# A change to a kernel

A Trainium2 kernel in Tile for eight cores. Each change is traced through the code before it is run; then its result is given, and at the end why.

## The inputs

From the reference program:

~~~python
kernel_name = 'mk_cond_resid_d2_seqx_r4_114e7a'
~~~

The reference program's inputs, by name, type and shape, before any split over the cores:

~~~text
x: bfloat16 [2, 1024, 256]
cond_1024: bfloat16 [2, 256]
mask_Bx1x1xS_ff0: bfloat16 [2, 1, 1, 1024]
L0_cond_Wx: bfloat16 [256, 1024]
L0_cond_Wh: bfloat16 [256, 1024]
L0_cond_b: bfloat16 [1024]
L1_cond_c_attn_w: bfloat16 [256, 768]
L1_cond_c_attn_b: bfloat16 [768]
L1_cond_c_proj_w: bfloat16 [256, 256]
L1_cond_c_proj_b: bfloat16 [256]
L1_cond_uk_w: bfloat16 [256, 256]
L1_cond_uk_b: bfloat16 [256]
L1_cond_uv_w: bfloat16 [256, 256]
L1_cond_uv_b: bfloat16 [256]
~~~

## The kernel

This version passes the check below. Lines that stand in the diff are not repeated here, as marked.

~~~python
from concourse import mybir, bass
from concourse.masks import make_identity
F32 = mybir.dt.float32
BF16 = mybir.dt.bfloat16
ACT = mybir.ActivationFunctionType
ALU = mybir.AluOpType
AX = mybir.AxisListType
L = 8
W = 18
NS = 128 // L
NJ = NS + 1
# ... lines 12 to 17 stand in the diff
    return {}
def kernel(tc, ins, outs):
    nc = tc.nc
    out = outs[0]
    pid = nc.partition_id()
    with tc.sbuf_pool(name="const", bufs=1) as const, tc.sbuf_pool(name="work", bufs=3) as work, tc.psum_pool(name="mi", bufs=2) as mi:
        x = ins["x"]
        xown = const.tile([128, 2, 256], BF16, name="xown")
        xpre = const.tile([PRE, 2, 256], BF16, name="xpre")
        wx = const.tile([128, 2, 1024], BF16, name="wx")
        wh = const.tile([128, 2, 1024], BF16, name="wh")
        rows8 = const.tile([8, 128], BF16, name="rows8")
        cond = const.tile([2, 256], BF16, name="cond")
# ... lines 31 to 44 stand in the diff
        make_identity(nc, ident[:])
        tab = const.tile([128, 2, 8], F32, name="tab")
        nc.vector.memset(tab[:, 0], 1e30)
        nc.vector.memset(tab[:, 1], 0.0)
        nc.vector.memset(tab[:, 0, 0:1], -100.0)
        nc.vector.memset(tab[:, 1, 0:1], 1.0)
        sel = const.tile([128, 2], F32, name="sel")
        nc.vector.tensor_copy(sel[:], tab[:, :, bass.ds(pid, 1)].rearrange("p a o -> p (a o)"))
        xT = const.tile([128, 2, 2, WIN], BF16, name="xT")
        condT = const.tile([128, 2, 2], BF16, name="condT")
        cond2T = const.tile([128, 2, 2], BF16, name="cond2T")
        bias = const.tile([128, 4, 2], F32, name="bias")
        xp = const.tile([128, 8, 2, WIN], BF16, name="xp")
        with tc.psum_pool(name="tp", bufs=1) as tp, tc.psum_pool(name="xps", bufs=4) as xps:
            wm = mi.tile([128, 512], F32, name="wm", tag="mi")
            for _ in range(4):
                nc.tensor.matmul(wm[:], lhsT=ones[:, 0:128], rhs=ones[:], start=True, stop=True)
            for k in range(2):
                p1 = tp.tile([128, 2, WIN], BF16, name=f"p1{k}")
                for b in range(2):
                    nc.tensor.transpose(p1[:, b, :PRE], xpre[:, b, k * 128:(k + 1) * 128], ident[:PRE, :PRE])
                for b in range(2):
                    nc.tensor.transpose(p1[:, b, PRE:], xown[:, b, k * 128:(k + 1) * 128], ident[:])
                if k == 0:
                    nc.vector.tensor_copy(xT[:, k], p1[:])
                else:
                    nc.scalar.copy(xT[:, k], p1[:])
            p2 = mi.tile([128, 8], BF16, name="p2", tag="mi")
            nc.tensor.transpose(p2[:], rows8[:], ident[:8, :8])
            for q in range(4):
                c = GCOL[q] // 128
                nc.vector.tensor_scalar(bias[:, q], p2[:, c:c + 2], GSC[q], None, op0=ALU.mult)
            for q in range(4):
                for hh in range(2):
                    pz = xps.tile([128, 2 * WIN], F32, name="pz")
                    c = GCOL[q] + hh * 128
                    for k in range(2):
                        nc.tensor.matmul(pz[:], lhsT=wx[:, k, c:c + 128], rhs=xT[:, k].rearrange("p b w -> p (b w)"), start=(k == 0), stop=(k == 1))
                    dst = xp[:, q * 2 + hh].rearrange("p b w -> p (b w)")
                    if hh == 0:
                        nc.vector.tensor_scalar(dst, pz[:], GSC[q], bias[:, q, hh:hh + 1], op0=ALU.mult, op1=ALU.add)
                    else:
                        nc.scalar.activation(dst, pz[:], ACT.Identity, scale=GSC[q], bias=bias[:, q, hh:hh + 1])
                if q == 1:
                    nc.vector.tensor_scalar(xp[:, 2:4, :, 0:PRE], xp[:, 2:4, :, 0:PRE], sel[:, 0:1], None, op0=ALU.min)
            nc.vector.tensor_scalar(xp[:, 4:8, :, 0:PRE], xp[:, 4:8, :, 0:PRE], sel[:, 0:1], None, op0=ALU.min)
            p4 = mi.tile([128, 2, 2], BF16, name="p4", tag="mi")
            for k in range(2):
                nc.tensor.transpose(p4[:, k], cond[:, k * 128:(k + 1) * 128], ident[:2, :2])
            nc.vector.tensor_scalar(cond2T[:], p4[:], 2.0, None, op0=ALU.mult)
# ... lines 95 to 142 stand in the diff
                            nc.vector.scalar_tensor_tensor(gn[:, 0], g[:, 3], 1.0, g[:, 1], op0=ALU.add, op1=ALU.mult)
                        else:
                            uv = work.tile([128, 2, 2 * NJ], F32, name=f"uv{b}")
# ... lines 146 to 176 stand in the diff
            nc.gpsimd.memset(caprow[:], 1e30)
            nc.gpsimd.memset(caprow[:, :, 16:17], 0.0)
            bv = const.tile([1, 2, 32], BF16, name="bv")
            nc.sync.dma_start(out=bv[:, 0], in_=ab[bass.ds(pid * 32 + 512, 32)].rearrange("(o f) -> o f", o=1))
            nc.sync.dma_start(out=bv[:, 1], in_=ins["L1_cond_uv_b"][bass.ds(pid * 32, 32)].rearrange("(o f) -> o f", o=1))
            ukb = const.tile([1, 32], BF16, name="ukb")
            nc.sync.dma_start(out=ukb[:], in_=ins["L1_cond_uk_b"][bass.ds(pid * 32, 32)].rearrange("(o f) -> o f", o=1))
            ukrow = const.tile([1, 2, 2, 32], BF16, name="ukrow")
            nc.gpsimd.memset(ukrow[:], 0.0)
            nc.gpsimd.memset(ukrow[:, :, :, 16:17], 4.0)
            for b in range(2):
                nc.gpsimd.tensor_copy(ukrow[:, b, :, 0:16], ukb[:].rearrange("o (h d) -> o h d", h=2))
            ukv = const.tile([32, 2, 256], BF16, name="ukv")
            nc.sync.dma_start(out=ukv[:, 0], in_=ins["L1_cond_uk_w"][bass.ds(pid * 32, 32), :])
            nc.sync.dma_start(out=ukv[:, 1], in_=ins["L1_cond_uv_w"][bass.ds(pid * 32, 32), :])
            mrow = const.tile([1, 2, 1024], BF16, name="mrow")
            nc.sync.dma_start(out=mrow[:], in_=ins["mask_Bx1x1xS_ff0"][:, 0, 0, :].rearrange("(o b) s -> o b s", o=1))
            wp = const.tile([128, 2, 256], BF16, name="wp")
            for h in range(2):
# ... lines 196 to 215 stand in the diff
                nc.gpsimd.memset(hmask[32 * pp:32 * pp + 32, pp:pp + 1], 0.25)
            hm32 = const.tile([32, 2], F32, name="hm32")
# ... lines 218 to 228 stand in the diff
            nc.gpsimd.memset(vimg[:], 1.0)
            kimgc = const.tile([128, 4], BF16, name="kimgc")
            pt = mi.tile([128, 2, 2, 32], BF16, name="pt", tag="mi")
            for i in range(2):
                for k in range(2):
                    nc.tensor.transpose(pt[:, i, k], ukv[:, i, k * 128:(k + 1) * 128], ident[:32, :32])
            ukv_T = const.tile([128, 2, 2, 32], BF16, name="ukvT")
            nc.vector.tensor_copy(ukv_T[:], pt[:])
            ukT, uvT = ukv_T[:, 0], ukv_T[:, 1]
            ukp = const.tile([128, 2, 2, 128], BF16, name="ukp")
            nc.gpsimd.memset(ukp[:], 0.0)
            for b in range(2):
                nc.gpsimd.tensor_copy(ukp[:, :, b, 64 * b:64 * b + 64].rearrange("p k (h e) -> p k h e", h=2)[:, :, :, 0:16], ukT.rearrange("p k (h d) -> p k h d", h=2))
            pk = mi.tile([128, 1], F32, name="pk", tag="mi")
            nc.tensor.matmul(pk[:], lhsT=ukrow[:].rearrange("o b h e -> o (b h e)"), rhs=ones[0:1, 0:1], start=True, stop=True, skip_group_check=True)
            for b in range(2):
                for k in range(2):
                    nc.tensor.matmul(pk[:], lhsT=ukp[:, k, b], rhs=condT[:, k, b:b + 1], start=False, stop=True, skip_group_check=True)
            nc.vector.tensor_scalar(kimgc[:], hmask[:], pk[:, 0:1], None, op0=ALU.mult)
            pv = mi.tile([128, 2, 2, 16], F32, name="pv", tag="mi")
            for b in range(2):
                for k in range(2):
                    nc.tensor.matmul(pv[:, b], lhsT=condT[:, k, b:b + 1].to_broadcast([128, 128]), rhs=uvT[:, k], start=(k == 0 and b == 0), stop=False, skip_group_check=True)
                nc.tensor.matmul(pv[:, b], lhsT=ones[0:1, 0:128], rhs=bv[:, 1], start=False, stop=True, skip_group_check=True)
            nc.vector.tensor_copy(vimg[:, :, :, 0:16], pv[:])
            wqT = const.tile([32, 2, 128], BF16, name="wqT")
            pw = mi.tile([32, 2, 128], BF16, name="pw", tag="mi")
            for k in range(2):
                nc.tensor.transpose(pw[:, k], wraw[:, k, 0], ident[:])
            nc.vector.tensor_copy(wqT[:], pw[:])
            p32 = mi.tile([32, 2], F32, name="p32", tag="mi")
            for k in range(2):
                nc.tensor.matmul(p32[:], lhsT=ukT[:, k], rhs=condT[:, k], start=(k == 0), stop=True, skip_group_check=True)
            nc.tensor.matmul(p32[:], lhsT=ukb[:], rhs=ones[0:1, 0:2], start=False, stop=True, skip_group_check=True)
            Z = const.tile([32, 4, 32], BF16, name="Z")
            nc.gpsimd.memset(Z[:], 0.0)
            for b in range(2):
                nc.vector.tensor_scalar(Z[:, 2 * b:2 * b + 2, 16], hm32[:], p32[:, b:b + 1], None, op0=ALU.mult)
            pzq = mi.tile([128, 2, 4, 32], F32, name="pzq", tag="mi")
# ... lines 268 to 318 stand in the diff
                def scores(n, kt):
                    hf, b = n // 2, n % 2
                    q0, q1 = 4 * hf, 4 * hf + 4
                    lo = max(kt, q0)
                    w = 128 * (q1 - lo)
# ... lines 324 to 344 stand in the diff
                    nc.vector.tensor_tensor(tot[:], tot0s[n][:], O[:, :, :, 0:17], op=ALU.add)
                    rec = work.tile([128, 4, 2, 1], F32, name="rec")
                    nc.vector.reciprocal(rec[:], tot[:, :, :, 16:17])
# ... lines 348 to 415 stand in the diff
~~~

## The check

Each version is built for the chip and then run in the instruction-level simulator with its race detector on. The run must end, and the outputs must be finite and agree with the reference within bounds. A version can fail by a data race, a semaphore race, a deadlock, NaN or inf, wrong values, a read of memory that it has not written, or a refusal by the build. The simulator fills memory that was never written with NaN and refuses most reads of bytes that still belong to an earlier tile. Tile gives a tile its slot at its first write; tiles of one tag take their slots in the order in which the code first writes them, while other ready work may be reordered; a deadlock over slots is found when the kernel is built. The race detector takes semaphore waits and drains, with what follows from them, as order. Queue order serves between TensorE's matmuls and transposes, except in the row-tile case below; on another engine it does not order a compute instruction's write after an earlier compute instruction's read, whatever the distance. It also counts as data races, when nothing orders them, two engines on one PSUM bank and 32-partition quadrant, reads included; two matmuls from different row tiles of one tiling mode into one bank and quadrant; and two Pool instructions in which different Q7 cores both read or both write the same 16 partitions, the cores being counted from each operand's start partition. A wait on an engine's compute instruction covers its earlier compute instructions. Most reads of SBUF or PSUM bytes last written under another tensor's name are refused, padding included.

## Change 1, to the kernel above

~~~diff
--- before.py
+++ after.py
@@ -12,6 +12,8 @@
 WIN = 128 + L + W
 PRE = L + W
 GCOL = [768, 256, 0, 512]
+ENG = mybir.EngineType
+PIECES = [(0, 6), (6, 8)]
 GSC = [4.0, 2.0, 2.0, 2.0]
 RG = [list(range(8))]
 def input_shard_spec():
@@ -31,14 +33,14 @@
         wxd = ins["L0_cond_Wx"][:, :].rearrange("(k p) (q c) -> p k q c", p=128, q=4)
         wxs = wx[:].rearrange("p k (q c) -> p k q c", q=4)
         nc.sync.dma_start(out=xown[:], in_=x[:, bass.ds(pid * 128, 128), :].rearrange("b t d -> t b d"))
-        nc.scalar.dma_start(out=xpre[:], in_=x[:, bass.ds(((pid + 7) % 8) * 128 + 128 - PRE, PRE), :].rearrange("b t d -> t b d"))
         for k in range(2):
             nc.scalar.dma_start(out=wxs[:, k, 1::2], in_=wxd[:, k, 1::2])
+        nc.sync.dma_start(out=xpre[:], in_=x[:, bass.ds(((pid + 7) % 8) * 128 + 128 - PRE, PRE), :].rearrange("b t d -> t b d"))
+        for k in range(2):
+            nc.scalar.dma_start(out=wxs[:, k, 0::2], in_=wxd[:, k, 0::2])
         nc.sync.dma_start(out=rows8[:], in_=ins["L0_cond_b"][:].rearrange("(q p) -> q p", p=128))
-        for k in range(2):
-            nc.sync.dma_start(out=wxs[:, k, 0::2], in_=wxd[:, k, 0::2])
+        nc.sync.dma_start(out=wh[:], in_=ins["L0_cond_Wh"][:, :].rearrange("(k p) f -> p k f", p=128))
         nc.sync.dma_start(out=cond[:], in_=ins["cond_1024"][:, :])
-        nc.sync.dma_start(out=wh[:], in_=ins["L0_cond_Wh"][:, :].rearrange("(k p) f -> p k f", p=128))
         ones = const.tile([128, 512], BF16, name="ones")
         nc.vector.memset(ones[:], 1.0)
         ident = const.tile([128, 128], BF16, name="ident")
@@ -95,48 +97,41 @@
             nc.vector.tensor_copy(condT[:], p4[:])
             nc.vector.tensor_scalar(wh[:, :, 768:], wh[:, :, 768:], 2.0, None, op0=ALU.mult)
         hb = const.tile([128, 2, 2, WIN + 1], BF16, name="hb")
-        mine = const.tile([128, 2, 2, 128], BF16, name="mine")
-        every = const.tile([128, 8, 2, 2, 128], BF16, name="every")
+        mine = [const.tile([128, 2, 2, hi - lo, NS], BF16, name=f"mine{p}") for p, (lo, hi) in enumerate(PIECES)]
+        every = const.tile([128, 8, 2, 2, L, NS], BF16, name="every")
+        ev = every[:].rearrange("p r k b i j -> p r k b (i j)")
         aTa = [const.tile([128, 8, 128], BF16, name=f"aTa{p}") for p in range(4)]
+        p3 = mi.tile([128, 8, 2], F32, name="p3", tag="mi")
         with tc.collective(replica_groups=RG, shared_outs=[every[:]] + [a[:] for a in aTa], sems=6) as cc:
-            with tc.psum_pool(name="z", bufs=1) as zp:
+            with tc.psum_pool(name="z", bufs=1) as zp, tc.manual_schedule(engines={ENG.PE, ENG.Activation, ENG.DVE}):
                 G = [work.tile([128, 5, 2 * NJ], F32, name=f"G{b}") for b in range(2)]
+                zts = [None, None]
+                def start(s, b):
+                    zts[b] = [zp.tile([128, 4, NJ], F32, name=f"zgf{b}"), zp.tile([128, 2, NJ], F32, name=f"zi{b}"), zp.tile([128, 2, NJ], F32, name=f"zo{b}")]
+                    for t, lo, n in ((0, 0, 4), (1, 4, 2), (2, 6, 2)):
+                        nc.tensor.matmul(zts[b][t][:], lhsT=ident[:], rhs=xp[:, lo:lo + n, b, s:s + L * NS + 1:L], start=True, stop=True, skip_group_check=True)
+                def gate(s, b, q):
+                    zt = zts[b]
+                    z, r = [(zt[0], 0), (zt[0], 2), (zt[1], 0), (zt[2], 0)][q]
+                    for hh in range(2):
+                        c = GCOL[q] + hh * 128
+                        for k in range(2):
+                            nc.tensor.matmul(z[:, r + hh], lhsT=wh[:, k, c:c + 128], rhs=hb[:, k, b, s:s + L * NS + 1:L], start=False, stop=True, skip_group_check=True)
+                for b in range(2):
+                    start(0, b)
                 for s in range(W + L):
-                    if s == 1:
-                        p3 = mi.tile([128, 8, 2], F32, name="p3", tag="mi")
-                        for q in range(4):
-                            for hh in range(2):
-                                c = GCOL[q] + hh * 128
-                                for k in range(2):
-                                    nc.tensor.matmul(p3[:, q * 2 + hh], lhsT=wh[:, k, c:c + 128], rhs=cond2T[:, k], start=(q + hh + k == 0), stop=True, skip_group_check=True)
-                        nc.vector.scalar_tensor_tensor(xp[:, :, :, PRE], p3[:], sel[:, 1:2], xp[:, :, :, PRE], op0=ALU.mult, op1=ALU.add)
-                    zts = []
-                    for b in range(2):
-                        zt = [zp.tile([128, 4, NJ], F32, name=f"zgf{b}"), zp.tile([128, 2, NJ], F32, name=f"zi{b}"), zp.tile([128, 2, NJ], F32, name=f"zo{b}")]
-                        zts.append(zt)
-                        for t, lo, n in ((0, 0, 4), (1, 4, 2), (2, 6, 2)):
-                            nc.tensor.matmul(zt[t][:], lhsT=ident[:], rhs=xp[:, lo:lo + n, b, s:s + L * NS + 1:L], start=True, stop=True, skip_group_check=True)
-                    def gate(b, q):
-                        zt = zts[b]
-                        zs = [(zt[0], 0), (zt[0], 2), (zt[1], 0), (zt[2], 0)]
-                        for hh in range(2):
-                            c = GCOL[q] + hh * 128
-                            for k in range(2):
-                                nc.tensor.matmul(zs[q][0][:, zs[q][1] + hh], lhsT=wh[:, k, c:c + 128], rhs=hb[:, k, b, s:s + L * NS + 1:L],
-                                                 start=False, stop=True, skip_group_check=True)
                     if s > 0:
                         for b in range(2):
                             for q in range(3):
-                                gate(b, q)
+                                gate(s, b, q)
                         for b in range(2):
-                            gate(b, 3)
+                            gate(s, b, 3)
                     keep = s in (W - 1, W + L - 1)
-                    gns = []
+                    gns, ths = [], []
                     for b in range(2):
-                        zt = zts[b]
                         g = G[b]
-                        nc.scalar.activation(g[:, 1:3], zt[0][:].rearrange("p (q h) j -> p q (h j)", q=2), ACT.Tanh, scale=0.25)
-                        nc.scalar.activation(g[:, 3], zt[1][:].rearrange("p h j -> p (h j)"), ACT.Tanh, scale=0.25)
+                        nc.scalar.activation(g[:, 1:3], zts[b][0][:].rearrange("p (q h) j -> p q (h j)", q=2), ACT.Tanh, scale=0.25)
+                        nc.scalar.activation(g[:, 3], zts[b][1][:].rearrange("p h j -> p (h j)"), ACT.Tanh, scale=0.25)
                         gn = work.tile([128, 5, 2 * NJ], F32, name=f"Gs{b}" if keep else f"G{b}", bufs=2 if keep else 3)
                         gns.append(gn)
                         if s == 0:
@@ -146,31 +141,43 @@
                             nc.vector.scalar_tensor_tensor(uv[:], g[:, 2:4], 1.0, g[:, 0:2], op0=ALU.add, op1=ALU.mult)
                             nc.vector.scalar_tensor_tensor(gn[:, 0], uv[:, 0], 0.5, uv[:, 1], op0=ALU.mult, op1=ALU.add)
                     for b in range(2):
-                        zt = zts[b]
-                        g = G[b]
-                        nc.scalar.activation(g[:, 4], zt[2][:].rearrange("p h j -> p (h j)"), ACT.Tanh, scale=0.25)
+                        nc.scalar.activation(G[b][:, 4], zts[b][2][:].rearrange("p h j -> p (h j)"), ACT.Tanh, scale=0.25)
+                    for b in range(2):
                         th = work.tile([128, 2, NJ], F32, name=f"th{b}")
                         nc.scalar.activation(th[:].rearrange("p h j -> p (h j)"), gns[b][:, 0], ACT.Tanh, scale=0.5)
-                        nc.vector.scalar_tensor_tensor(hb[:, :, b, s + 1:s + 2 + L * NS:L], g[:, 4].rearrange("p (h j) -> p h j", h=2), 1.0, th[:], op0=ALU.add, op1=ALU.mult)
+                        nc.vector.scalar_tensor_tensor(hb[:, :, b, s + 1:s + 2 + L * NS:L], G[b][:, 4].rearrange("p (h j) -> p h j", h=2), 1.0, th[:], op0=ALU.add, op1=ALU.mult)
                         G[b] = gns[b]
+                    if s == 0:
+                        for q in range(4):
+                            for hh in range(2):
+                                c = GCOL[q] + hh * 128
+                                for k in range(2):
+                                    nc.tensor.matmul(p3[:, q * 2 + hh], lhsT=wh[:, k, c:c + 128], rhs=cond2T[:, k], start=(q + hh + k == 0), stop=True, skip_group_check=True)
+                        nc.vector.scalar_tensor_tensor(xp[:, :, :, PRE], p3[:], sel[:, 1:2], xp[:, :, :, PRE], op0=ALU.mult, op1=ALU.add)
+                    if s + 1 < W + L:
+                        for b in range(2):
+                            start(s + 1, b)
                     if s >= W:
                         i = s - W
+                        p = [n for n, (lo, hi) in enumerate(PIECES) if lo <= i < hi][0]
+                        lo, hi = PIECES[p]
                         for b in range(2):
-                            nc.vector.scalar_tensor_tensor(mine[:, :, b, i::L], hb[:, :, b, PRE + 1 + i::L], 0.5, xT[:, :, b, PRE + i::L], op0=ALU.mult, op1=ALU.add)
-                inc = cc.remote_dma_broadcast_einops(every[:].rearrange("p r k b t -> p r (k b t)"), mine[:].rearrange("p k b t -> p (k b t)"), remote_sem=cc.sems[0], repeat="R p f -> S p R f")
-                cc.wait_inc(cc.sems[0], inc, acquire=[every[:]])
+                            nc.vector.scalar_tensor_tensor(mine[p][:, :, b, i - lo], hb[:, :, b, PRE + 1 + i::L], 0.5, xT[:, :, b, PRE + i::L], op0=ALU.mult, op1=ALU.add)
+                        if i == hi - 1:
+                            inc = cc.remote_dma_broadcast_einops(every[:, :, :, :, lo:hi].rearrange("p r k b i j -> p r (k b) (i j)"), mine[p][:].rearrange("p k b i j -> p (k b) (i j)"),
+                                                                 remote_sem=cc.sems[p], repeat="R p f i -> S p R f i")
+                            cc.wait_inc(cc.sems[p], inc, acquire=[every[:, :, :, :, lo:hi]])
             aw = ins["L1_cond_c_attn_w"][:, :].rearrange("(k p) (i c) -> p k i c", p=128, i=3)
             ab = ins["L1_cond_c_attn_b"][:]
             wraw = const.tile([128, 2, 3, 32], BF16, name="wraw")
             for k in range(2):
                 nc.sync.dma_start(out=wraw[:, k], in_=aw[:, k, :, bass.ds(pid * 32, 32)])
-            qkrow = const.tile([1, 2, 2, 2, 32], BF16, name="qkrow")
+            qkrow = const.tile([1, 2, 2, 32], BF16, name="qkrow")
             nc.gpsimd.memset(qkrow[:], 0.0)
-            nc.gpsimd.memset(qkrow[:, 0, :, :, 17:18], 4.0)
-            nc.gpsimd.memset(qkrow[:, 1, :, :, 16:17], 4.0)
+            nc.gpsimd.memset(qkrow[:, 0, :, 17:18], 4.0)
+            nc.gpsimd.memset(qkrow[:, 1, :, 16:17], 4.0)
             for i in range(2):
-                for b in range(2):
-                    nc.sync.dma_start(out=qkrow[:, i, b, :, 0:16], in_=ab[bass.ds(pid * 32 + 256 * i, 32)].rearrange("(o h d) -> o h d", o=1, h=2))
+                nc.sync.dma_start(out=qkrow[:, i, :, 0:16], in_=ab[bass.ds(pid * 32 + 256 * i, 32)].rearrange("(o h d) -> o h d", o=1, h=2))
             bqc = const.tile([32, 1], BF16, name="bqc")
             nc.sync.dma_start(out=bqc[:], in_=ab[bass.ds(pid * 32, 32)].rearrange("(p o) -> p o", o=1))
             caprow = const.tile([1, 4, 32], BF16, name="caprow")
@@ -196,20 +203,23 @@
                 nc.sync.dma_start(out=wp[:, h], in_=ins["L1_cond_c_proj_w"][:, :].rearrange("(r h d) f -> h r d f", h=2, d=16)[h])
             bp = const.tile([1, 256], BF16, name="bp")
             nc.sync.dma_start(out=bp[:], in_=ins["L1_cond_c_proj_b"][:].rearrange("(o f) -> o f", o=1))
-            wq = const.tile([128, 2, 2, 128], BF16, name="wq")
-            wk = const.tile([128, 2, 2, 128], BF16, name="wk")
-            nc.gpsimd.memset(wq[:], 0.0)
-            nc.gpsimd.memset(wk[:], 0.0)
-            for b in range(2):
-                for t, i in ((wk, 1), (wq, 0)):
-                    nc.gpsimd.tensor_copy(t[:, :, b, 64 * b:64 * b + 64].rearrange("p k (h e) -> p k h e", h=2)[:, :, :, 0:16], wraw[:, :, i].rearrange("p k (h d) -> p k h d", h=2))
-            cm = const.tile([128, 128], BF16, name="cm")
-            nc.gpsimd.memset(cm[:], 0.0)
-            nc.gpsimd.affine_select(cm[:], cm[:], pattern=[[1, 128]], compare_op=ALU.is_ge, fill=-30000.0, base=0, channel_multiplier=-1)
-            hot = const.tile([1, 2, 4, 32], BF16, name="hot")
+            wqk = const.tile([128, 2, 2, 128], BF16, name="wqk")
+            nc.gpsimd.memset(wqk[:], 0.0)
+            for b in range(2):
+                for i in range(2):
+                    nc.gpsimd.tensor_copy(wqk[:, :, b, 64 * i:64 * i + 64].rearrange("p k (h e) -> p k h e", h=2)[:, :, :, 0:16], wraw[:, :, i].rearrange("p k (h d) -> p k h d", h=2))
+            tok = const.tile([128, 2, 128], BF16, name="tok")
+            nc.gpsimd.iota(tok[:, 0], pattern=[[1, 8], [8, 16]], base=0, channel_multiplier=0, allow_small_or_imprecise_dtypes=True)
+            nc.gpsimd.iota(tok[:, 1], pattern=[[1, 128]], base=0, channel_multiplier=0, allow_small_or_imprecise_dtypes=True)
+            ptk = mi.tile([128, 128], BF16, name="ptk", tag="mi")
+            nc.tensor.transpose(ptk[:], tok[:, 0], ident[:])
+            tokp = const.tile([128, 1], F32, name="tokp")
+            nc.vector.tensor_copy(tokp[:], ptk[:, 0:1])
+            cm = const.tile([128, 2, 128], BF16, name="cm")
+            nc.vector.tensor_scalar(cm[:], tok[:], tokp[:, 0:1], -30000.0, op0=ALU.is_lt, op1=ALU.mult)
+            hot = const.tile([1, 4, 32], BF16, name="hot")
             nc.gpsimd.memset(hot[:], 0.0)
-            for b in range(2):
-                nc.gpsimd.memset(hot[:, b, 2 * b:2 * b + 2, 17:18], 1.0)
+            nc.gpsimd.memset(hot[:, 2:4, 17:18], 1.0)
             hmask = const.tile([128, 4], F32, name="hmask")
             nc.gpsimd.memset(hmask[:], 0.0)
             for pp in range(4):
@@ -218,11 +228,11 @@
             nc.gpsimd.memset(hm32[:], -0.25)
             nc.gpsimd.affine_select(hm32[:, 0:1], hm32[:, 0:1], pattern=[[0, 1]], compare_op=ALU.is_ge, fill=0.0, base=15, channel_multiplier=-1)
             nc.gpsimd.affine_select(hm32[:, 1:2], hm32[:, 1:2], pattern=[[0, 1]], compare_op=ALU.is_ge, fill=0.0, base=-16, channel_multiplier=1)
-            Qm = [const.tile([128, 512], BF16, name=f"Qm{hf}") for hf in range(2)]
+            Qm = [[const.tile([128, 512], BF16, name=f"Qm{hf}{b}") for b in range(2)] for hf in range(2)]
             Kz = [[const.tile([128, 512], BF16, name=f"Kz{hf}{g}") for g in range(4)] for hf in range(2)]
             for hf in range(2):
-                for g in range(4):
-                    nc.gpsimd.memset(Kz[hf][g][:], 0.0)
+                for t in Kz[hf] + Qm[hf]:
+                    nc.gpsimd.memset(t[:], 0.0)
             Va = const.tile([128, 2, 8, 2, 17], BF16, name="Va")
             nc.gpsimd.memset(Va[:], 1.0)
             vimg = const.tile([128, 2, 2, 17], F32, name="vimg")
@@ -268,51 +278,61 @@
             for k in range(2):
                 nc.tensor.matmul(pzq[:, k], lhsT=wqT[:, k], rhs=Z[:], start=(k == 0), stop=True, skip_group_check=True)
             for b in range(2):
-                nc.vector.tensor_copy(wq[:, :, b, 64 * b:64 * b + 64].rearrange("p k (h e) -> p k h e", h=2)[:, :, :, 16], pzq[:, :, 2 * b:2 * b + 2, 16])
+                nc.vector.tensor_copy(wqk[:, :, b, 0:64].rearrange("p k (h e) -> p k h e", h=2)[:, :, :, 16], pzq[:, :, 2 * b:2 * b + 2, 16])
             pb = mi.tile([128, 4], F32, name="pb", tag="mi")
-            nc.tensor.matmul(pb[:, 0:1], lhsT=qkrow[:, 0].rearrange("o b h e -> o (b h e)"), rhs=ones[0:1, 0:1], start=True, stop=True, skip_group_check=True)
-            nc.tensor.matmul(pb[:, 0:1], lhsT=Z[:].rearrange("p g e -> p (g e)"), rhs=bqc[:], start=False, stop=True, skip_group_check=True)
-            nc.tensor.matmul(pb[:, 1:2], lhsT=qkrow[:, 1].rearrange("o b h e -> o (b h e)"), rhs=ones[0:1, 0:1], start=False, stop=True, skip_group_check=True)
+            nc.tensor.matmul(pb[:, 0:2], lhsT=qkrow[:].rearrange("o i h e -> o (i h e)"), rhs=ones[0:1, 0:2], start=True, stop=True, skip_group_check=True)
             nc.tensor.matmul(pb[:, 2:3], lhsT=caprow[:].rearrange("o g e -> o (g e)"), rhs=ones[0:1, 0:1], start=False, stop=True, skip_group_check=True)
+            for b in range(2):
+                nc.tensor.matmul(pb[0:64, b:b + 1], lhsT=Z[:, 2 * b:2 * b + 2].rearrange("p g e -> p (g e)"), rhs=bqc[:], start=False, stop=True, skip_group_check=True)
             qkb = const.tile([128, 3], F32, name="qkb")
             nc.vector.tensor_copy(qkb[:], pb[:, 0:3])
-            nc.vector.tensor_scalar(qkb[:, 1:2], qkb[:, 1:2], 0.25, None, op0=ALU.mult)
+            nc.vector.tensor_scalar(qkb[64:128, 0:2], qkb[64:128, 0:2], 0.25, None, op0=ALU.mult)
+            bpf = const.tile([128, 256], F32, name="bpf")
+            pbp = mi.tile([128, 256], F32, name="pbp", tag="mi")
+            nc.tensor.matmul(pbp[:], lhsT=ones[0:1, 0:128], rhs=bp[:], start=True, stop=True)
+            nc.vector.tensor_copy(bpf[:], pbp[:])
+            xnat = const.tile([128, 4, 2, 128], BF16, name="xnat")
             pimg = const.tile([128, 4, 4, 2], F32, name="pimg")
             with tc.psum_pool(name="st", bufs=2, reuse_waits="tile") as stp, tc.psum_pool(name="op", bufs=2, reuse_waits="tile") as op:
-                def keys(hf):
-                    pK = mi.tile([128, 4, 128], F32, name="pK", tag="mi")
-                    for b in range(2):
-                        nc.tensor.matmul(pK[:].rearrange("p r t -> p (r t)"), lhsT=hot[:, b].rearrange("o g e -> o (g e)"), rhs=mrow[:, b, 512 * hf:512 * hf + 512], start=(b == 0), stop=True, skip_group_check=True)
-                    for b in range(2):
+                pqk = {}
+                def qk(hf, b):
+                    t = pqk[hf, b] = mi.tile([128, 4, 128], F32, name="pqk", tag="mi")
+                    nc.tensor.matmul(t[:].rearrange("p r t -> p (r t)"), lhsT=hot[:].rearrange("o g e -> o (g e)"),
+                                     rhs=mrow[:, b, 512 * hf:512 * hf + 512].rearrange("o (r j i) -> o r i j", r=4, i=L), start=True, stop=True, skip_group_check=True)
+                    for k in range(2):
+                        nc.tensor.matmul(t[:], lhsT=wqk[:, k, b], rhs=ev[:, 4 * hf:4 * hf + 4, k, b], start=False, stop=True, skip_group_check=True)
+                def key_rows(hf, b, h, eng, lo=0, hi=512):
+                    g = 2 * b + h
+                    dst, src, bb = Kz[hf][g][32 * g:32 * g + 32, lo:hi], pqk[hf, b][64 + 32 * h:96 + 32 * h].rearrange("p r t -> p (r t)")[:, lo:hi], qkb[64 + 32 * h:96 + 32 * h, b:b + 1]
+                    if eng is nc.scalar:
+                        nc.scalar.activation(dst, src, ACT.Identity, scale=0.25, bias=bb)
+                    else:
+                        nc.vector.tensor_scalar(dst, src, 0.25, bb, op0=ALU.mult, op1=ALU.add)
+                def query_rows(hf, b):
+                    dst, src = Qm[hf][b][64 * b:64 * b + 64, :], pqk[hf, b][0:64].rearrange("p r t -> p (r t)")
+                    if (hf, b) == (1, 1):
+                        dst = dst.rearrange("p (r j i) -> p r j i", r=4, i=L)
+                        src = src.rearrange("p (r i j) -> p r j i", r=4, i=L)
+                    nc.vector.tensor_scalar(dst, src, qkb[0:64, b:b + 1], qkb[0:64, 2:3], op0=ALU.add, op1=ALU.min)
+                pvv = op.tile([128, 2, 8, 2, 16], F32, name="pvv", tag="O")
+                def values(b):
+                    if b == 0:
+                        nc.tensor.matmul(pvv[:].rearrange("p b t h d -> p (b t) (h d)"), lhsT=ones[0:1, 0:128], rhs=bv[:, 0:1].to_broadcast([1, 16, 32]), start=True, stop=True, skip_group_check=True)
+                    for t in range(8):
                         for k in range(2):
-                            nc.tensor.matmul(pK[:], lhsT=wk[:, k, b], rhs=every[:, 4 * hf:4 * hf + 4, k, b], start=False, stop=True, skip_group_check=True)
-                    for g in range(4):
-                        dst, src, bb = Kz[hf][g][32 * g:32 * g + 32], pK[32 * g:32 * g + 32].rearrange("p r t -> p (r t)"), qkb[32 * g:32 * g + 32, 1:2]
-                        if hf == 0 and g < 2:
-                            nc.scalar.activation(dst, src, ACT.Identity, scale=0.25, bias=bb)
-                        else:
-                            nc.vector.tensor_scalar(dst, src, 0.25, bb, op0=ALU.mult, op1=ALU.add)
-                def queries(hf):
-                    pQ = mi.tile([128, 4, 128], F32, name="pQ", tag="mi")
-                    for b in range(2):
-                        for k in range(2):
-                            nc.tensor.matmul(pQ[:], lhsT=wq[:, k, b], rhs=every[:, 4 * hf:4 * hf + 4, k, b], start=(b + k == 0), stop=True, skip_group_check=True)
-                    nc.vector.tensor_scalar(Qm[hf][:], pQ[:].rearrange("p r t -> p (r t)"), qkb[:, 0:1], qkb[:, 2:3], op0=ALU.add, op1=ALU.min)
-                def values():
-                    pvv = op.tile([128, 2, 8, 2, 16], F32, name="pvv", tag="O")
-                    nc.tensor.matmul(pvv[:].rearrange("p b t h d -> p (b t) (h d)"), lhsT=ones[0:1, 0:128], rhs=bv[:, 0:1].to_broadcast([1, 16, 32]), start=True, stop=True, skip_group_check=True)
-                    for b in range(2):
-                        for t in range(8):
-                            for k in range(2):
-                                nc.tensor.matmul(pvv[:, b, t].rearrange("p h d -> p (h d)"), lhsT=every[:, t, k, b], rhs=wraw[:, k, 2], start=False, stop=True, skip_group_check=True)
-                        nc.vector.tensor_copy(Va[:, b, :, :, 0:16], pvv[:, b])
-                Ot, tot0s, obs = {}, {}, {}
+                            nc.tensor.matmul(pvv[:, b, t].rearrange("p h d -> p (h d)"), lhsT=ev[:, t, k, b], rhs=wraw[:, k, 2], start=False, stop=True, skip_group_check=True)
+                def value_rows(b):
+                    nc.vector.tensor_copy(Va[:, b, :, :, 0:16], pvv[:, b])
+                Ot, tot0s, obs, PTs, atts = {}, {}, {}, {}, {}
                 def begin(n):
                     hf, b = n // 2, n % 2
                     O = Ot[n] = op.tile([128, 512], F32, name="O")
                     psi = O[:, 256:264].rearrange("p (r h) -> p r h", h=2)
                     for r in range(4):
-                        nc.tensor.matmul(psi[:, r], lhsT=Qm[hf][:, 128 * r:128 * r + 128], rhs=kimgc[:, 2 * b:2 * b + 2], start=(r == 0), stop=True, skip_group_check=True)
+                        nc.tensor.matmul(psi[:, r], lhsT=Qm[hf][b][:, 128 * r:128 * r + 128], rhs=kimgc[:, 2 * b:2 * b + 2], start=(r == 0), stop=True, skip_group_check=True)
+                def image(n):
+                    b = n % 2
+                    psi = Ot[n][:, 256:264].rearrange("p (r h) -> p r h", h=2)
                     nc.scalar.activation(pimg[:, n], psi, ACT.Exp)
                     tot0 = tot0s[n] = work.tile([128, 4, 2, 17], F32, name="tot0")
                     nc.gpsimd.tensor_tensor(tot0[:], pimg[:, n].unsqueeze(3).to_broadcast([128, 4, 2, 17]), vimg[:, b].unsqueeze(1).to_broadcast([128, 4, 2, 17]), op=ALU.mult)
@@ -324,21 +344,19 @@
                     pst = stp.tile([128, 2, 512], F32, name="pst", tag="st")
                     for h in range(2):
                         kz = Kz[kt // 4][2 * b + h][:, 128 * (kt % 4):128 * (kt % 4) + 128]
-                        nc.tensor.matmul(pst[:, h, 0:w], lhsT=kz, rhs=Qm[hf][:, 128 * (lo - q0):512], start=True, stop=kt < q0, skip_group_check=True)
+                        nc.tensor.matmul(pst[:, h, 0:w], lhsT=kz, rhs=Qm[hf][b][:, 128 * (lo - q0):512], start=True, stop=kt < q0, skip_group_check=True)
                         if kt >= q0:
-                            nc.tensor.matmul(pst[:, h, 0:128], lhsT=ident[:], rhs=cm[:], start=False, stop=True, skip_group_check=True)
-                    PT = work.tile([128, 2, 512], BF16, name="PT", bufs=4)
+                            nc.tensor.matmul(pst[:, h, 0:128], lhsT=ident[:], rhs=cm[:, 1 if n == 3 else 0], start=False, stop=True, skip_group_check=True)
+                    PT = PTs[n, kt] = work.tile([128, 2, 512], BF16, name="PT", bufs=4)
                     nc.scalar.activation(PT[:, :, 0:w], pst[:, :, 0:w], ACT.Exp)
-                    return PT
-                def pv_mm(n, kt, PT):
+                def weigh(n, kt):
                     hf, b = n // 2, n % 2
                     q0, q1 = 4 * hf, 4 * hf + 4
                     lo = max(kt, q0)
                     O = Ot[n][:, 0:256].rearrange("p (r h e) -> p r h e", r=4, h=2)
                     for h in range(2):
                         for qt in range(lo, q1):
-                            nc.tensor.matmul(O[:, qt - q0, h, 0:17], lhsT=PT[:, h, 128 * (qt - lo):128 * (qt - lo) + 128], rhs=Va[:, b, kt, h], start=(kt + h == 0 and qt == lo), stop=True, skip_group_check=True)
-                atts = {}
+                            nc.tensor.matmul(O[:, qt - q0, h, 0:17], lhsT=PTs[n, kt][:, h, 128 * (qt - lo):128 * (qt - lo) + 128], rhs=Va[:, b, kt, h], start=False, stop=True, skip_group_check=True)
                 def normalise(n):
                     O = Ot[n][:, 0:256].rearrange("p (r h e) -> p r h e", r=4, h=2)
                     tot = work.tile([128, 4, 2, 17], F32, name="tot")
@@ -348,68 +366,82 @@
                     att = atts[n] = work.tile([128, 4, 2, 16], BF16, name="att")
                     nc.vector.tensor_tensor(att[:], tot[:, :, :, 0:16], rec[:].to_broadcast([128, 4, 2, 16]), op=ALU.mult)
                 def send(n):
-                    pa = mi.tile([128, 128], BF16, name="pa", tag="mi")
-                    nc.tensor.transpose(pa[:], atts[n][:].rearrange("p a h d -> p (a h d)"), ident[:])
+                    pa = Ot[n][:, 272:400]
+                    nc.tensor.matmul(pa, lhsT=atts[n][:].rearrange("p a h d -> p (a h d)"), rhs=ident[:], start=False, stop=True, skip_group_check=True)
                     aT = work.tile([128, 128], BF16, name="aT")
-                    nc.vector.tensor_copy(aT[:], pa[:])
+                    nc.vector.tensor_copy(aT[:], pa)
                     inc = cc.remote_dma_broadcast_einops(aTa[n][:], aT[:], remote_sem=cc.sems[2 + n], repeat="R (x d) t -> S (R d) x t", sizes={"x": 8})
                     cc.wait_inc(cc.sems[2 + n], inc, acquire=[aTa[n][:]])
-                def residual(n, i, po):
+                def residual(n, i, po, start):
                     hf, b = n // 2, n % 2
                     for k in range(2):
-                        nc.tensor.matmul(po[:, 128 * k:128 * k + 128], lhsT=every[:, 4 * hf + i, k, b], rhs=ident[:], start=False, stop=True, skip_group_check=True)
+                        lhsT = xnat[:, i, k] if n == 3 else ev[:, 4 * hf + i, k, b]
+                        nc.tensor.matmul(po[:, 128 * k:128 * k + 128], lhsT=lhsT, rhs=ident[:], start=start and k == 0, stop=True, skip_group_check=True)
                 def proj(n, i, po):
                     for k in range(2):
                         nc.tensor.matmul(po, lhsT=aTa[n][:, 2 * i + k], rhs=wp[:, k], start=False, stop=True, skip_group_check=True)
-                def store(n, ob, lo, hi, eng):
+                def chunk(n, c):
                     hf, b = n // 2, n % 2
-                    eng.dma_start(out=out[b, 512 * hf + 128 * lo:512 * hf + 128 * hi, :].rearrange("(a t) f -> t a f", t=128), in_=ob)
-                def chunk(n, c):
                     po = mi.tile([128, 2, 256], F32, name="po", tag="mi")
-                    nc.tensor.matmul(po[:], lhsT=ones[0:1, 0:128], rhs=bp[:].unsqueeze(1).to_broadcast([1, 2, 256]), start=True, stop=True, skip_group_check=True)
                     for i in range(2):
-                        residual(n, 2 * c + i, po[:, i])
+                        residual(n, 2 * c + i, po[:, i], i == 0)
+                    for i in range(2):
                         proj(n, 2 * c + i, po[:, i])
-                    if c == 0:
-                        obs[n] = work.tile([128, 4, 256], BF16, name="ob")
-                    nc.vector.tensor_copy(obs[n][:, 2 * c:2 * c + 2], po[:])
-                    if c == 1:
-                        store(n, obs[n][:], 0, 4, nc.sync)
-                keys(0)
-                queries(0)
-                values()
+                    ob = work.tile([128, 2, 256], BF16, name="ob")
+                    nc.vector.tensor_tensor(ob[:], po[:], bpf[:].unsqueeze(1).to_broadcast([128, 2, 256]), op=ALU.add)
+                    for i in range(2):
+                        t0 = 512 * hf + 256 * c + 128 * i
+                        nc.sync.dma_start(out=out[b, t0:t0 + 128, :].rearrange("(j i) f -> i j f", i=L), in_=ob[:, i])
+                for r in range(4):
+                    nc.gpsimd.tensor_copy(xnat[:, r].rearrange("p k (j i) -> p k j i", i=L), every[:, 4 + r, :, 1].rearrange("p k i j -> p k j i"))
                 units = [(n, kt) for n in range(4) for kt in range(4 + 4 * (n // 2))]
-                extra = {2: [lambda: keys(1)], 4: [lambda: queries(1)], 11: [lambda: chunk(0, 0)], 12: [lambda: chunk(0, 1)], 14: [lambda: chunk(1, 0)], 15: [lambda: chunk(1, 1)],
-                         20: [lambda: chunk(2, 0)], 22: [lambda: chunk(2, 1)]}
-                prev = None
-                late = None
-                for u, (n, kt) in enumerate(units):
-                    if kt == 0:
-                        begin(n)
-                    PT = scores(n, kt)
-                    if prev:
-                        pv_mm(*prev)
-                        if late is not None:
-                            send(late)
-                            late = None
-                        if prev[0] != n:
-                            normalise(prev[0])
-                            late = prev[0]
-                    for f in extra.get(u, []):
-                        f()
-                    prev = (n, kt, PT)
-                pv_mm(*prev)
-                normalise(3)
-                send(3)
-                po = stp.tile([128, 4, 256], F32, name="po3", tag="st")
-                for c in range(2):
-                    nc.tensor.matmul(po[:, 2 * c:2 * c + 2], lhsT=ones[0:1, 0:128], rhs=bp[:].unsqueeze(1).to_broadcast([1, 2, 256]), start=True, stop=True, skip_group_check=True)
-                for i in range(4):
-                    residual(3, i, po[:, i])
-                for i in range(4):
-                    proj(3, i, po[:, i])
-                obl = [work.tile([128, 2, 256], BF16, name=f"obl{c}") for c in range(2)]
-                nc.vector.tensor_copy(obl[0][:], po[:, 0:2])
-                nc.scalar.copy(obl[1][:], po[:, 2:4])
-                store(3, obl[0][:], 0, 2, nc.sync)
-                store(3, obl[1][:], 2, 4, nc.scalar)
+                V, S = nc.vector, nc.scalar
+                extra = {
+                    0: [lambda: key_rows(0, 0, 0, S, 128, 512), lambda: key_rows(0, 0, 1, S, 128, 512), lambda: value_rows(0), lambda: values(1), lambda: query_rows(0, 1), lambda: key_rows(0, 1, 0, V), lambda: key_rows(0, 1, 1, V)],
+                    1: [lambda: value_rows(1), lambda: qk(1, 0)],
+                    2: [lambda: query_rows(1, 0), lambda: key_rows(1, 0, 0, V)],
+                    3: [lambda: qk(1, 1)],
+                    4: [lambda: key_rows(1, 0, 1, V)],
+                    5: [lambda: query_rows(1, 1), lambda: key_rows(1, 1, 0, V), lambda: key_rows(1, 1, 1, V)],
+                    9: [lambda: chunk(0, 0)], 10: [lambda: chunk(0, 1)], 12: [lambda: chunk(1, 0)], 13: [lambda: chunk(1, 1)],
+                    18: [lambda: chunk(2, 0)], 19: [lambda: chunk(2, 1)],
+                }
+                with tc.manual_schedule(engines={ENG.PE, ENG.Activation, ENG.DVE}):
+                    qk(0, 0)
+                    query_rows(0, 0)
+                    key_rows(0, 0, 0, S, 0, 128)
+                    key_rows(0, 0, 1, S, 0, 128)
+                    qk(0, 1)
+                    values(0)
+                    late = None
+                    for u, (n, kt) in enumerate(units):
+                        if kt == 0:
+                            begin(n)
+                        scores(n, kt)
+                        if kt == 0:
+                            image(n)
+                        if u:
+                            pn, pk = units[u - 1]
+                            weigh(pn, pk)
+                            if late is not None:
+                                send(late)
+                                late = None
+                            if pn != n:
+                                normalise(pn)
+                                late = pn
+                        for f in extra.get(u, []):
+                            f()
+                    weigh(*units[-1])
+                    normalise(3)
+                    po = stp.tile([128, 4, 256], F32, name="po3", tag="st")
+                    for c in range(2):
+                        nc.tensor.matmul(po[:, 2 * c:2 * c + 2], lhsT=ones[0:1, 0:128], rhs=bp[:].unsqueeze(1).to_broadcast([1, 2, 256]), start=True, stop=True, skip_group_check=True)
+                    send(3)
+                    for i in range(4):
+                        residual(3, i, po[:, i], False)
+                    for i in range(4):
+                        proj(3, i, po[:, i])
+                    for c, (eng, copy) in enumerate(((nc.sync, nc.vector.tensor_copy), (nc.scalar, nc.scalar.copy))):
+                        ob = work.tile([128, 2, 256], BF16, name=f"obl{c}")
+                        copy(ob[:], po[:, 2 * c:2 * c + 2])
+                        eng.dma_start(out=out[1, 512 + 256 * c:768 + 256 * c, :].rearrange("(a t) f -> t a f", t=128), in_=ob[:])
~~~

### Trace

1. Hunks in order.
 - Constants `ENG`, `PIECES`.
 - Load order and queues of `xpre`, `wx`, `wh`.
 - `mine` is split into 6+2 columns; `every` becomes [r,k,b,i,j]; `p3` moves out.
 - Recurrence under `manual_schedule`, with `start(s+1)` issued early and two broadcasts on `sems[0]`, `sems[1]`.
 - `qkrow` shrinks; `wqk` replaces `wq`, `wk`; `tok`/`ptk`/`tokp` are new and `cm` is rebuilt; `hot` shrinks.
 - `Qm` becomes per batch, with memsets.
 - `pb` layout, `bpf`, `xnat`.
 - `qk`, `key_rows`, `query_rows`, `values`, `begin`/`image`, `weigh`, `send` into O, `chunk`, the tail.

2. Loads. `wxs[:, k, 1::2]` and `0::2` cover q = 1,3 and 0,2 for both k, so `wx` is whole. `xpre`, `rows8`, `wh`, `cond` are each loaded once.

3. Z banks. Six one-bank tiles, bufs=1, plus two `mi` banks make 8. Does `start(s+1, b)` overwrite sums still to be read? Its tiles need the old ones released, whose last readers are the step's Tanh calls on `zts[b][0..2]`. Those stand earlier in the code, and `gate(s, ...)` precedes them on TensorE. The order is consistent; no slot cycle. `start=True` clears the bank and `gate` adds with start=False.

4. `p3` is now made at s=0 after `hb`, and `xp[..., PRE]` is updated before `start(1)`. PRE=26 is read by windows s+8j: s=2 with j=3, s=10, s=18. Steps 0 and 1 do not touch column 26, so the update precedes its first reader. Last window: s=25, stop 25+129=154=WIN, in bounds.

5. `mine`. i=0 reads hb 27::8 in a row of 155: 16 columns. i=5 (s=23): 32::8, 16 columns, and piece 0 is sent since hi-1=5. i=7 (s=25): 34::8, 16 columns, and piece 1 is sent. hb columns 19+i+8(j+1) were written in that same step by `s + 1:s + 2 + L * NS:L`. Token i+8j lands at position 16i+j.

6. Broadcasts. Piece 0 is (k b)=4 by 96, piece 1 is 4 by 32; in `every` the k,b strides 256,128 merge, and the sliced (i j) stays contiguous. Separate semaphores 0 and 1 have separate waits; `sems[2 + n]` gives 2..5, so 6 suffice and none is shared. The two `acquire` slices together cover `every`. Could a TensorE read miss piece 1? `ev` reads span all i, so they depend on both acquires. How the helper lowers a four-axis pattern is not shown.

7. Bias and weights. `pb[:, 0:2]` starts the bank; rows 0-63 are q, 64-127 k. Column 2 finds cleared bits and overwrites; `pb[0:64, b:b + 1]` adds from Z groups 2b, 2b+1. These contractions all start at partition 0, hence one row tile. Scaling rows 64:128 by 0.25 makes k's e=16 entry 1.0, and q's e=17 stays 4.0; `hot[:, 2:4, 17:18]` puts the mask in key e=17, times 0.25 times 4: unchanged arithmetic. The pzq column goes to `wqk[:, :, b, 0:64]`, e=16, the query half.

8. Causal mask. `tok[:, 0]` at 16i+j holds i+8j, at most 127, exact in bf16. The transpose puts the token of position p on partition p; `tokp` takes column 0. `is_lt` then times -30000 masks queries earlier than the key. `cm[:, 0]` has permuted queries, `cm[:, 1]` natural ones, used for n=3. The iota pattern 8x16 against a flat 128 view has equal counts; the passing `pv[:, b]` matmul shows such a mismatch accepted for matmul only, so for iota this stays a small risk.

9. Query and key rows. `query_rows` reads pqk partitions 0:64 and scalars `qkb[0:64]`, writing at 64b; starts 0 and 64 are legal quadrants. `key_rows` reads 64+32h with its scalar on the same partitions, writing 32g. Only `nc.vector`/`nc.scalar` touch PSUM. Rows not written in `Qm` and `Kz` come from `for t in Kz[hf] + Qm[hf]` memsets. For (1,1), source (r i j) to destination (r j i) yields natural order, matching `cm[:, 1]`, `xnat` and the final natural store.

10. First unit: `scores(0,0)` needs Kz columns 0:128 only, written before. Extra 0 writes 128:512 before unit 1, and `value_rows(0)` before `weigh(0,0)`. Unit 4 (b=1) finds Qm[0][1], Kz[0][2..3] from extra 0 and Va[b=1] from extra 1. Unit 8 needs the hf=1 keys for b=0, finished at extra 4; unit 16 those for b=1, extra 5.

11. Slots. mi: pqk(0,0), (0,1); (1,0) at u=1 after all reads of (0,0) in extra 0; (1,1) at u=3 takes (0,1)'s. Those are read out by extras 4 and 5, before `chunk` at 9. Tag O: pvv, O0; O1 at u=4 after `value_rows(1)`; O2 at u=8 after `send(0)` at u=5; O3 at u=16 after `send(1)` at u=9. st is 4 banks, op 2, mi 2: 8. The tail's `po3` follows the reads of older pst tiles. No release stands after the write that needs it.

12. Does dropping `weigh`'s start spoil sums? `begin` starts r=0 at columns 256:264 over 128 partitions; the PSUM rule in the Trainium skill is that this clears the whole bank's bits, so each of columns 0:256 is overwritten at kt=0 and added to afterwards. `send` writes 272:400, float32, also clear, disjoint from psi. `tensor_copy(aT[:], pa)` reads defined data, and any two engines on the bank are serialised by the tile dependencies.

13. `chunk`: `residual` with i=0,k=0 starts the bank, the other three quarters overwrite, then `proj` adds; `bpf` supplies the bias with one PSUM input. The store gives [8,16,256] against [128,256]; the same mismatch passes in the `wp[:, h]` load. Rows 16i+j go to t0+8j+i, correct. Tail: `po3` starts each bank once with the bias, then residual and proj add.

14. Pool additions start at partition 0 (iota, `wqk`, `xnat`); `xnat` copies read `every` after both acquires.

15. Weighing: order, slots, bits and permutations close. The riskiest new access is `weigh` and `send` without start in the O bank, closed by `start=(r == 0)` in `begin`. Remaining doubt lies in the builder's handling of the four-axis broadcast and of iota. A pass is forecast.

Verdict before the run: it passes the check (chance of passing: 75 in 100).

### Result

The version passed the check.

## Why change 1 passed

A near version read memory that it had not written, or went out of bounds:

~~~text
concourse.bass_interp.WorkerFailure: Worker process crashed during simulation: 1 (exit code 1), 2 (exit code 1), 3 (exit code 1), 4 (exit code 1), 5 (exit code 1), 6 (exit code 1), 7 (exit code 1), 8 (exit code 1)
Worker 1 raised RuntimeError: Attempt to read data for sbuf tensor Qm0_1963 (id: 203) accessed memory that's partially uninitialized
(The other workers' errors are in this exception's `raised`, and on stderr.)
~~~

From that version to this one:

~~~diff
--- before.py
+++ after.py
@@ -229,9 +229,9 @@
             nc.gpsimd.affine_select(hm32[:, 0:1], hm32[:, 0:1], pattern=[[0, 1]], compare_op=ALU.is_ge, fill=0.0, base=15, channel_multiplier=-1)
             nc.gpsimd.affine_select(hm32[:, 1:2], hm32[:, 1:2], pattern=[[0, 1]], compare_op=ALU.is_ge, fill=0.0, base=-16, channel_multiplier=1)
-            Qm = [const.tile([128, 512], BF16, name=f"Qm{hf}") for hf in range(2)]
+            Qm = [[const.tile([128, 512], BF16, name=f"Qm{hf}{b}") for b in range(2)] for hf in range(2)]
             Kz = [[const.tile([128, 512], BF16, name=f"Kz{hf}{g}") for g in range(4)] for hf in range(2)]
             for hf in range(2):
-                for g in range(4):
-                    nc.gpsimd.memset(Kz[hf][g][:], 0.0)
+                for t in Kz[hf] + Qm[hf]:
+                    nc.gpsimd.memset(t[:], 0.0)
             Va = const.tile([128, 2, 8, 2, 17], BF16, name="Va")
             nc.gpsimd.memset(Va[:], 1.0)
@@ -310,5 +310,5 @@
                         nc.vector.tensor_scalar(dst, src, 0.25, bb, op0=ALU.mult, op1=ALU.add)
                 def query_rows(hf, b):
-                    dst, src = Qm[hf][64 * b:64 * b + 64, :], pqk[hf, b][0:64].rearrange("p r t -> p (r t)")
+                    dst, src = Qm[hf][b][64 * b:64 * b + 64, :], pqk[hf, b][0:64].rearrange("p r t -> p (r t)")
                     if (hf, b) == (1, 1):
                         dst = dst.rearrange("p (r j i) -> p r j i", r=4, i=L)
@@ -330,5 +330,5 @@
                     psi = O[:, 256:264].rearrange("p (r h) -> p r h", h=2)
                     for r in range(4):
-                        nc.tensor.matmul(psi[:, r], lhsT=Qm[hf][:, 128 * r:128 * r + 128], rhs=kimgc[:, 2 * b:2 * b + 2], start=(r == 0), stop=True, skip_group_check=True)
+                        nc.tensor.matmul(psi[:, r], lhsT=Qm[hf][b][:, 128 * r:128 * r + 128], rhs=kimgc[:, 2 * b:2 * b + 2], start=(r == 0), stop=True, skip_group_check=True)
                 def image(n):
                     b = n % 2
@@ -345,5 +345,5 @@
                     for h in range(2):
                         kz = Kz[kt // 4][2 * b + h][:, 128 * (kt % 4):128 * (kt % 4) + 128]
-                        nc.tensor.matmul(pst[:, h, 0:w], lhsT=kz, rhs=Qm[hf][:, 128 * (lo - q0):512], start=True, stop=kt < q0, skip_group_check=True)
+                        nc.tensor.matmul(pst[:, h, 0:w], lhsT=kz, rhs=Qm[hf][b][:, 128 * (lo - q0):512], start=True, stop=kt < q0, skip_group_check=True)
                         if kt >= q0:
                             nc.tensor.matmul(pst[:, h, 0:128], lhsT=ident[:], rhs=cm[:, 1 if n == 3 else 0], start=False, stop=True, skip_group_check=True)
~~~

The change makes the query image one tile per batch, and each `query_rows(hf, b)` call writes only half of it: `Qm[hf][b][64 * b:64 * b + 64, :]`. The readers take all 128 partitions: `lhsT=Qm[hf][b][:, 128 * r:128 * r + 128]` in `begin`, and `rhs=Qm[hf][b][:, 128 * (lo - q0):512]` in `scores`. The other 64 rows are made defined only by `for t in Kz[hf] + Qm[hf]:` with `nc.gpsimd.memset(t[:], 0.0)`. Tile orders that memset before the partial write and the reads.

The near version kept one `Qm{hf}` for both batches and zeroed only `Kz`. In the printed order `query_rows(0, 0)` comes before unit 0, where `begin(0)` and `scores(0, 0)` read all of `Qm[0]`; `query_rows(0, 1)` stands later, in `extra[0]`. At those reads rows 64 to 127 had no writer, hence "partially uninitialized" for `Qm0_1963`. The message does not say whether `begin` or `scores` read first; `begin(0)` is likely, being first in the code.

Zero rows in the keys would not have helped, since the checker tests the operand itself, and unwritten memory holds NaN. With the memsets, the unwritten half is zero and meets the zero rows of `Kz`, or masked entries of `kimgc`, so it adds nothing.

The trace in hindsight. The forecast was right. Step 9 decided it: "Rows not written in `Qm` and `Kz` come from `for t in Kz[hf] + Qm[hf]` memsets" is the line that the near version lacks. Step 15 nevertheless ranked the O bank as the riskiest access and did not list `Qm` there.

Step 4 is true: column 26 = 2 + 8·3 is first read at s=2, and the update is issued at s=0, before `start(1)`.

Step 10 is false in "Unit 8 needs the hf=1 keys for b=0", and likewise for unit 16. `scores` takes `Kz[kt // 4]`, so `Kz[1]` is first read at kt=4, in units 12 and 20; units 8 and 16 need the hf=1 queries, written in extras 2 and 5. Step 12 overstates "each of columns 0:256": `weigh` writes columns 0:17 of each group of 32, and `normalise` reads only those. Neither slip changes a conclusion.

The pass settles the two doubts left open in steps 6 and 8, the four-axis broadcast and the iota pattern, for build and simulator. It settles nothing about the chip. Step 6 rested on unseen lowering, step 8 on a likeness to a matmul.

To carry over. When a shared tile that several calls fill in parts is read before the last part is written, or is split per call, check that every full-partition read finds all rows written, by a memset of the same tile if nothing else.
